# A change to a kernel

A Trainium2 kernel in Tile for eight cores. Each change is traced through the code before it is run; then its result is given, and at the end why.

## The inputs

From the reference program:

~~~python
kernel_name = 'mk_adj_resnorm_d1_adj_r2_8c29f2'
_drawn_inputs = setup_float32
def setup_float32(seed: int=0):
    np.random.seed(seed)
    _w = jnp.asarray
    def _rec_inputs():
        import jax
        import jax.numpy as jnp
        _gk = jax.random.key(0)
        x = -0.000929 + 1 * jax.random.normal(jax.random.fold_in(_gk, 1), (1354, 128), jnp.float32)
        _a = jax.random.bernoulli(jax.random.fold_in(_gk, 2), 0.00295421, (1354, 1354))
        _af = _a.astype(jnp.float32)
        adj = _af
        return (x, adj)
    x, adj = _rec_inputs()
    def _L0_gnn_setup():
        import jax, jax.numpy as jnp
        import numpy as np
        N = 4096
        F_IN = 128
        FILTERS = 128
        EDGE_PROB = 0.004
        key = jax.random.key(0)
        k_x, k_a, k_w1, k_w2, k_w3 = jax.random.split(key, 5)
        x = jax.random.normal(k_x, (N, F_IN), dtype=jnp.float32)
        A = (jax.random.uniform(k_a, (N, N)) < EDGE_PROB).astype(jnp.float32)
        scale = 1.0 / np.sqrt(F_IN)
        W1 = jax.random.normal(k_w1, (F_IN, FILTERS), dtype=jnp.float32) * scale
        W2 = jax.random.normal(k_w2, (F_IN, FILTERS), dtype=jnp.float32) * scale
        W3 = jax.random.normal(k_w3, (F_IN, FILTERS), dtype=jnp.float32) * scale
        return {'x': x, 'A': A, 'W1': W1, 'W2': W2, 'W3': W3}
    _L0_gnn_all = _L0_gnn_setup()
    _L0_gnn_in = {k: v for k, v in _L0_gnn_all.items() if k in ('W1', 'W2', 'W3')}
    del _L0_gnn_all
    return {'x': x, 'adj': adj, 'L0_gnn_W1': _L0_gnn_in['W1'], 'L0_gnn_W2': _L0_gnn_in['W2'], 'L0_gnn_W3': _L0_gnn_in['W3']}
def setup_float32(seed=0):
    import zlib
    import numpy as np
    out = dict(_drawn_inputs(seed))
    spreads = {}
    factors = {}
    for name, (base, spread) in spreads.items():
        noise = np.random.default_rng([zlib.crc32(name.encode()), seed]).standard_normal(out[name].shape)
        drawn = base * np.exp(spread * noise) if base else spread * noise
        out[name] = jnp.asarray(drawn.astype(out[name].dtype))
    for name, factor in factors.items():
        out[name] = (out[name] * factor).astype(out[name].dtype)
    return out
def setup_inputs():
    return {k: jnp.asarray(v).astype(jnp.bfloat16) for k, v in setup_float32(0).items()}
~~~

## The kernel

This version passes the check below.

~~~python
import concourse.bass as bass
from concourse import mybir
N, F, C = 1354, 128, 8
J = (6, 5)
Q = (15, 16)
R = (Q[0] * J[0], Q[1] * J[1])
START = (0, N - C * R[1])
K = (START[1] // J[0], C * Q[1])
OFF = (0, 128)
W = 256
H = (0, 64, F)
BF = mybir.dt.bfloat16
FP = mybir.dt.float32
PSUM = bass.MemoryType.PSUM
GROUPS = [list(range(C))]
LOCAL = 13
def input_shard_spec():
    return {}
def kernel(tc, ins, outs):
    nc = tc.nc
    x, adj = ins["x"], ins["adj"]
    w = [ins["L0_gnn_W%d" % i] for i in (1, 2, 3)]
    out = outs[0]
    ACT = mybir.ActivationFunctionType
    ALU = mybir.AluOpType
    EN = mybir.EngineType
    AX = mybir.AxisListType
    def rows(src, c):
        return src[START[c]:START[c] + C * R[c], :]
    with (
        tc.sbuf_pool(name="sb", bufs=1) as sb,
        tc.tile_pool(name="pa", bufs=1, space=PSUM) as pa,
    ):
        wz = sb.tile([128, 512], BF, name="wz")
        ar = [sb.tile([R[t], N], BF, name="ar%d" % t) for t in range(2)]
        xs = [sb.tile([C * Q[c], J[c], F], BF, name="xs%d" % c) for c in range(2)]
        sel = [sb.tile([C * Q[c], Q[c]], BF, name="sel%d" % c) for c in range(2)]
        wt = [sb.tile([F, F], BF, name="w%d" % i) for i in range(3)]
        wc = [sb.tile([F, F], BF, name="wc%d" % i) for i in range(3)]
        at = [sb.tile([128, J[c], W], BF, name="at%d" % c) for c in range(2)]
        xt = [sb.tile([F, 128], BF, name="xt%d" % t) for t in range(2)]
        yp = [[sb.tile([R[t], H[h + 1] - H[h]], BF, name="yp%d_%d" % (t, h)) for h in range(2)] for t in range(2)]
        gp = [[sb.tile([C * Q[t], J[t], H[h + 1] - H[h]], BF, name="gp%d_%d" % (t, h)) for h in range(2)]
              for t in range(2)]
        gat = [[[sb.tile([C * Q[t], J[t], H[h + 1] - H[h]], BF, name="g%d_%d_%d" % (s, t, h)) for h in range(2)]
                for t in range(2)] for s in range(2)]
        y = [[[sb.tile([R[t], H[h + 1] - H[h]], BF, name="y%d_%d_%d" % (s, t, h)) for h in range(2)]
              for t in range(2)] for s in range(2)]
        yo = [sb.tile([R[t], F], BF, name="yo%d" % t) for t in range(2)]
        go = [sb.tile([C * Q[t], J[t], F], BF, name="go%d" % t) for t in range(2)]
        def tiles(src, c):
            return rows(src, c).rearrange("(m k) f -> m k f", k=J[c])
        nc.scalar.dma_start(out=xs[0][:], in_=tiles(x, 0))
        nc.scalar.dma_start(out=xs[1][:], in_=tiles(x, 1))
        nc.scalar.dma_start(out=wt[2][:], in_=w[2][:, :])
        pid = nc.sync.partition_id()
        base = [nc.s_assert_within(pid * R[t], 0, (C - 1) * R[t]) for t in range(2)]
        def own(src, t):
            return rows(src, t)[bass.ds(base[t], R[t]), :]
        cut = 128 * J[0]
        nc.sync.dma_start(out=ar[0][:, 0:cut], in_=own(adj, 0)[:, 0:cut])
        nc.sync.dma_start(out=ar[0][:, cut:N], in_=own(adj, 0)[:, cut:N])
        nc.sync.dma_start(out=ar[1][:], in_=own(adj, 1))
        ident = sb.tile([128, 128], BF, name="ident")
        nc.gpsimd.memset(ident[:], 0.0)
        masked = nc.gpsimd.affine_select(
            out=ident[:], in_=ident[:], compare_op=ALU.not_equal, fill=1.0, base=0,
            pattern=[[-1, 128]], channel_multiplier=1)
        pads = []
        for t in range(2):
            for u in range(2):
                pads.append(nc.gpsimd.memset(at[t][:, :, OFF[u] + R[u] - R[u] % 2:OFF[u] + 128], 0.0))
            pads.append(nc.gpsimd.memset(xt[t][:, R[t] - R[t] % 2:128], 0.0))
        w2_load = nc.gpsimd.dma_start(out=wt[1][:], in_=w[1][:, :])
        w1_load = nc.gpsimd.dma_start(out=wt[0][:], in_=w[0][:, :])
        chain = [masked] + pads + [w2_load, w1_load]
        for sooner, later in zip(chain, chain[1:]):
            tc.add_manual_dep(later.ins, sooner.ins.name, mybir.DependencyInfo(
                mybir.DependencyClass.NoSync, mybir.DependencyReason.SCHED_ONLY), reason="needed in this order")
        ws = [sb.tile([F, 1], FP, name="ws%d" % i) for i in range(3)]
        def minus_mean(i):
            wj = sb.tile([F, F], BF, name="wj%d" % i)
            nc.vector.tensor_scalar(wj[:], wt[i][:], -1.0 / F, None, op0=ALU.mult, op1=ALU.add, accum_out=ws[i][:])
        def center(i):
            nc.vector.tensor_scalar(wc[i][:], wt[i][:], ws[i][:], 1.0 / 3, op0=ALU.add, op1=ALU.mult)
        pwarm = pa.tile([128, 512], FP, name="f")
        def warm(n, width=128):
            for _ in range(n):
                nc.tensor.matmul(pwarm[:, 0:width], wz[:, 0:128], wz[:, 0:width], start=True, stop=True)
        shared = [gp[t][h][:] for h in range(2) for t in range(2)] + [gat[s][t][h][:] for s in range(2) for t in range(2) for h in range(2)] + [go[t][:] for t in range(2)]
        with (
            tc.manual_schedule(engines={EN.PE, EN.DVE, EN.Activation}),
            tc.collective(replica_groups=GROUPS, sems=len(shared), shared_outs=shared) as cc,
        ):
            def bcast(sem, dst, src, pattern, held=None, **sizes):
                inc = cc.remote_dma_broadcast_einops(
                    dst, src, remote_sem=cc.sems[sem], local_sem=cc.sems[LOCAL], repeat=pattern, sizes=sizes)
                sources.append(src)
                earlier, trigger = trigger_of.get(0), cc.last_trigger
                trigger_of[0] = trigger
                if earlier is not None:
                    tc.add_manual_dep(trigger.ins, earlier.ins.name, mybir.DependencyInfo(
                        mybir.DependencyClass.NoSync, mybir.DependencyReason.SCHED_ONLY), reason="pieces leave in this order")
                if held is not None:
                    held.append((inc, dst, trigger))
                    if len(held) < 2:
                        return trigger
                    wait = cc.wait_inc(cc.sems[sem], sum(i for i, _, _ in held), acquire=[d for _, d, _ in held])
                    for _, _, e in held:
                        tc.declare_no_dep(wait.ins, e.ins, reason="the arrival count covers the own rows")
                    return trigger
                wait = cc.wait_inc(cc.sems[sem], inc, acquire=[dst])
                tc.declare_no_dep(wait.ins, trigger.ins, reason="the arrival count covers the own rows")
                if sem >= 11:
                    tc.add_manual_dep(wait.ins, trigger.ins.name, mybir.DependencyInfo(
                        mybir.DependencyClass.NoSync, mybir.DependencyReason.SCHED_ONLY), reason="the send comes first")
                return trigger
            sent = {}
            trigger_of = {}
            sources = []
            def arrived(reader, key):
                tc.declare_no_dep(reader.ins, sent[key].ins, reason="the arrival count covers the own rows")
            def send(s, t, h):
                sent[s, t, h] = bcast(3 + 4 * s + 2 * t + h, gat[s][t][h][:], y[s][t][h][:],
                      "R (q k) f -> S (R q) k f", k=J[t])
            def columns(t, c, k):
                k0 = START[c] + k
                return ar[t][:, k0:k0 + 127 * J[c] + 1:J[c]]
            def turn(t, c, k0, k1, p, copy, between=()):
                n = R[t]
                for k in range(k0, k1):
                    nc.tensor.transpose(p[:, k - k0, 0:n], columns(t, c, k), ident[:n, :n])
                    for step in between:
                        step()
                    between = ()
                copy(at[c][:, k0:k1, OFF[t]:OFF[t] + n], p[:, 0:k1 - k0, 0:n])
            def bank(name):
                return pa.tile([128, 6, 128], BF, name=name)
            def own_features(t):
                p = pa.tile([128, J[t], Q[t]], FP, name="bc"[t])
                for k in range(J[t]):
                    nc.tensor.matmul(p[:, k, :], xs[t][:, k, :], sel[t][:], start=True, stop=True)
                copy = nc.vector.tensor_copy if t else nc.scalar.copy
                copy(xt[t][:, 0:R[t]].rearrange("f (q k) -> f k q", k=J[t]), p[:])
            held = []
            def share(t, h):
                sent["p", t, h] = bcast((t, 2)[h], gp[t][h][:], yp[t][h][:], "R (q k) f -> S (R q) k f",
                                        held=held if h else None, k=J[t])
            def third(t):
                p = pa.tile([128, F], FP, name="de"[t])
                if t == 0:
                    nc.tensor.matmul(p[:], xt[t][:], wt[2][:], start=True, stop=False)
                    nc.tensor.matmul(p[:], xt[t][:], low[:].to_broadcast([F, F]), start=False, stop=True)
                    for h in range(2):
                        nc.scalar.activation(yp[t][h][:], p[0:R[t], H[h]:H[h + 1]], ACT.Copy, scale=1.0 / 3)
                    share(0, 0)
                    return
                nc.tensor.matmul(p[:], xt[t][:], wc[2][:], start=True, stop=True)
                nc.scalar.copy(yp[t][0][:], p[0:R[t], H[0]:H[1]])
                share(1, 0)
                share(0, 1)
                def rest():
                    nc.vector.tensor_copy(yp[t][1][:], p[0:R[t], H[1]:H[2]])
                    share(1, 1)
                return rest
            def product(s, p, order, done, open_groups):
                for c, h, t, *ks in order:
                    f = slice(H[h], H[h + 1])
                    if c == 3:
                        nc.tensor.matmul(p(t, h), xt[t][:], wc[1][:, f], start=False, stop=False)
                        continue
                    for k in range(*(ks or (J[c],))):
                        if s == 0:
                            g, key = gp[c][h][0:K[c], k, :], ("p", c, h)
                        else:
                            g, key = gat[s - 1][c][h][0:K[c], k, :], (s - 1, c, h)
                        mm = nc.tensor.matmul(p(t, h), at[c][0:K[c], k, OFF[t]:OFF[t] + 128], g,
                                              start=not open_groups and c == 0 and k == 0,
                                              stop=(c == 1 and (s < 2 or h == 1) and k == J[c] - 1))
                        arrived(mm, key)
                    if c == 1 and k == J[c] - 1:
                        done(t, h)
            def piece(s, p):
                def leave(t, h):
                    nc.scalar.copy(y[s][t][h][:], p[h][t][0:R[t], :])
                    send(s, t, h)
                return leave
            nc.vector.memset(wz[:], 0.0)
            vid = nc.vector.partition_id()
            junk = sb.tile([128, 1], FP, name="junk")
            nc.vector.memset(junk[:], 1.0)
            nc.scalar.activation(junk[:], junk[:], ACT.Abs_reciprocal_sqrt)
            for c in range(2):
                first = nc.s_assert_within(vid * Q[c], 0, (C - 1) * Q[c])
                nc.vector.tensor_copy(sel[c][:], ident[0:C * Q[c], bass.ds(first, Q[c])])
            level = sb.tile([128, 128], BF, name="level")
            nc.vector.tensor_scalar(level[:], ident[:], -1.0 / F, None, op0=ALU.add)
            low = sb.tile([F, 1], BF, name="low")
            least = sb.tile([F, F], BF, name="least")
            nc.vector.tensor_scalar(least[:], wt[2][:], -1.0 / F, None, op0=ALU.mult, op1=ALU.add, accum_out=low[:])
            warm(5, 512)
            own_features(0)
            warm(1, 512)
            nc.vector.tensor_copy(ws[2][:], low[:])
            own_features(1)
            center(2)
            third(0)
            pf = [pa.tile([128, F], FP, name="gh"[t]) for t in range(2)]
            def residual(t):
                nc.tensor.matmul(pf[t][:], xt[t][:], level[:], start=True, stop=False)
            dve, act = nc.vector.tensor_copy, nc.scalar.copy
            turn(0, 0, 0, 3, bank("a"), dve)
            later = []
            turn(0, 0, 3, 6, bank("b"), act, between=[lambda: later.append(third(1))])
            later[0]()
            turn(0, 1, 0, 3, bank("c"), act)
            minus_mean(1)
            turn(0, 1, 3, 5, bank("f"), dve)
            for h in range(2):
                f = slice(H[h], H[h + 1])
                after = nc.gpsimd.tensor_scalar(wc[1][:, f], wt[1][:, f], ws[1][:], 1.0 / 3, op0=ALU.add, op1=ALU.mult)
                tc.add_manual_dep(after.ins, trigger_of[0].ins.name, mybir.DependencyInfo(
                    mybir.DependencyClass.NoSync, mybir.DependencyReason.SCHED_ONLY), reason="pieces leave in this order")
                trigger_of[0] = after
            turn(1, 0, 0, 3, bank("d"), dve)
            turn(1, 0, 3, 6, bank("e"), act)
            turn(1, 1, 0, 3, bank("a"), dve)
            turn(1, 1, 3, 5, bank("b"), act)
            minus_mean(0)
            center(0)
            p1 = [[pa.tile([128, H[h + 1] - H[h]], FP, name=n) for n in names] for h, names in enumerate(("cd", "fe"))]
            product(0, lambda t, h: p1[h][t][:],
                    [(0, 0, 0), (1, 0, 0, 0, 4), (3, 0, 0), (1, 0, 0, 4, 5), (0, 0, 1), (3, 0, 1), (1, 0, 1),
                     (0, 1, 0), (3, 1, 0), (1, 1, 0), (0, 1, 1), (3, 1, 1), (1, 1, 1)], piece(0, p1), False)
            p2 = [[pa.tile([128, H[h + 1] - H[h]], FP, name=n) for n in names] for h, names in enumerate(("ab", "cd"))]
            for h in range(2):
                for t in range(2):
                    nc.tensor.matmul(p2[h][t][:], xt[t][:], wc[0][:, H[h]:H[h + 1]],
                                     start=True, stop=False)
            product(1, lambda t, h: p2[h][t][:],
                    [(0, 0, 0), (0, 0, 1, 0, 5), (1, 0, 0), (0, 0, 1, 5, 6), (1, 0, 1),
                     (0, 1, 0), (0, 1, 1, 0, 4), (1, 1, 0), (0, 1, 1, 4, 6), (1, 1, 1)], piece(1, p2), True)
            residual(0)
            residual(1)
            def finish(t, h):
                if h == 0:
                    return
                n = R[t]
                sq = sb.tile([n, F], BF, name="sq%d" % t)
                ss = sb.tile([n, 1], FP, name="ss%d" % t)
                nc.scalar.activation(sq[:], pf[t][0:n, :], ACT.Square, scale=F ** -0.5, accum_out=ss[:])
                nc.scalar.activation(ss[:], ss[:], ACT.Abs_reciprocal_sqrt, bias=1e-5)
                nc.vector.tensor_tensor(yo[t][0:n, :], pf[t][0:n, :], ss[:].to_broadcast([n, F]), op=ALU.mult)
                sent[t] = bcast(11 + t, go[t][:], yo[t][:], "R (q k) f -> S (R q) k f", k=J[t])
            product(2, lambda t, h: pf[t][:, H[h]:H[h + 1]],
                    [(0, 0, 0), (0, 0, 1), (1, 0, 1), (1, 0, 0, 0, 4),
                     (0, 1, 1), (1, 0, 0, 4, 5), (1, 1, 1), (0, 1, 0), (1, 1, 0)], finish, True)
            cc.wait_inc(cc.sems[LOCAL], len(sources) * nc.gpsimd.remote_dma_broadcast_local_sem_inc,
                        acquire_for_writing=sources, block_collective=True)
        for c in (1, 0):
            dst = out[START[c]:START[c] + K[c] * J[c], :].rearrange("(m k) f -> m k f", k=J[c])
            store = nc.sync.dma_start(out=dst, in_=go[c][0:K[c]])
            tc.declare_no_dep(store.ins, sent[c].ins, reason="the arrival count covers the own rows")
            tc.add_manual_dep(store.ins, sent[c].ins.name, mybir.DependencyInfo(
                mybir.DependencyClass.NoSync, mybir.DependencyReason.SCHED_ONLY), reason="the send comes first")
~~~

## The check

Each version is built for the chip and then run in the instruction-level simulator with its race detector on. The run must end, and the outputs must be finite and agree with the reference within bounds. A version can fail by a data race, a semaphore race, a deadlock, NaN or inf, wrong values, a read of memory that it has not written, or a refusal by the build. The simulator fills memory that was never written with NaN and refuses most reads of bytes that still belong to an earlier tile. Tile gives a tile its slot at its first write; tiles of one tag take their slots in the order in which the code first writes them, while other ready work may be reordered; a deadlock over slots is found when the kernel is built.

## Change 1, to the kernel above

~~~diff
--- before.py
+++ after.py
@@ -4,6 +4,7 @@
 J = (6, 5)
 Q = (15, 16)
 R = (Q[0] * J[0], Q[1] * J[1])
+CUT = (3, 3)
 START = (0, N - C * R[1])
 K = (START[1] // J[0], C * Q[1])
 OFF = (0, 128)
@@ -13,7 +14,7 @@
 FP = mybir.dt.float32
 PSUM = bass.MemoryType.PSUM
 GROUPS = [list(range(C))]
-LOCAL = 13
+LOCAL = 15
 def input_shard_spec():
     return {}
 def kernel(tc, ins, outs):
@@ -47,7 +48,8 @@
         y = [[[sb.tile([R[t], H[h + 1] - H[h]], BF, name="y%d_%d_%d" % (s, t, h)) for h in range(2)]
               for t in range(2)] for s in range(2)]
         yo = [sb.tile([R[t], F], BF, name="yo%d" % t) for t in range(2)]
-        go = [sb.tile([C * Q[t], J[t], F], BF, name="go%d" % t) for t in range(2)]
+        part = [[(0, CUT[t]), (CUT[t], J[t])] for t in range(2)]
+        go = [[sb.tile([C * Q[t], b - a, F], BF, name="go%d_%d" % (t, a)) for a, b in part[t]] for t in range(2)]
         def tiles(src, c):
             return rows(src, c).rearrange("(m k) f -> m k f", k=J[c])
         nc.scalar.dma_start(out=xs[0][:], in_=tiles(x, 0))
@@ -87,7 +89,7 @@
         def warm(n, width=128):
             for _ in range(n):
                 nc.tensor.matmul(pwarm[:, 0:width], wz[:, 0:128], wz[:, 0:width], start=True, stop=True)
-        shared = [gp[t][h][:] for h in range(2) for t in range(2)] + [gat[s][t][h][:] for s in range(2) for t in range(2) for h in range(2)] + [go[t][:] for t in range(2)]
+        shared = [gp[t][h][:] for h in range(2) for t in range(2)] + [gat[s][t][h][:] for s in range(2) for t in range(2) for h in range(2)] + [go[t][i][:] for t in range(2) for i in range(2)]
         with (
             tc.manual_schedule(engines={EN.PE, EN.DVE, EN.Activation}),
             tc.collective(replica_groups=GROUPS, sems=len(shared), shared_outs=shared) as cc,
@@ -251,15 +253,18 @@
                 nc.scalar.activation(sq[:], pf[t][0:n, :], ACT.Square, scale=F ** -0.5, accum_out=ss[:])
                 nc.scalar.activation(ss[:], ss[:], ACT.Abs_reciprocal_sqrt, bias=1e-5)
                 nc.vector.tensor_tensor(yo[t][0:n, :], pf[t][0:n, :], ss[:].to_broadcast([n, F]), op=ALU.mult)
-                sent[t] = bcast(11 + t, go[t][:], yo[t][:], "R (q k) f -> S (R q) k f", k=J[t])
+                for i, (a, b) in enumerate(part[t]):
+                    sent[t, i] = bcast(11 + 2 * t + i, go[t][i][:], yo[t][:].rearrange("(q k) f -> q k f", k=J[t])[:, a:b, :],
+                                       "R q k f -> S (R q) k f")
             product(2, lambda t, h: pf[t][:, H[h]:H[h + 1]],
                     [(0, 0, 0), (0, 0, 1), (1, 0, 1), (1, 0, 0, 0, 4),
                      (0, 1, 1), (1, 0, 0, 4, 5), (1, 1, 1), (0, 1, 0), (1, 1, 0)], finish, True)
+            for c, i, queue in ((1, 0, nc.gpsimd), (1, 1, nc.sync), (0, 0, nc.gpsimd), (0, 1, nc.sync)):
+                a, b = part[c][i]
+                dst = out[START[c]:START[c] + K[c] * J[c], :].rearrange("(m k) f -> m k f", k=J[c])[:, a:b, :]
+                store = queue.dma_start(out=dst, in_=go[c][i][0:K[c]])
+                tc.declare_no_dep(store.ins, sent[c, i].ins, reason="the arrival count covers the own rows")
+                tc.add_manual_dep(store.ins, sent[c, i].ins.name, mybir.DependencyInfo(
+                    mybir.DependencyClass.NoSync, mybir.DependencyReason.SCHED_ONLY), reason="the send comes first")
             cc.wait_inc(cc.sems[LOCAL], len(sources) * nc.gpsimd.remote_dma_broadcast_local_sem_inc,
                         acquire_for_writing=sources, block_collective=True)
-        for c in (1, 0):
-            dst = out[START[c]:START[c] + K[c] * J[c], :].rearrange("(m k) f -> m k f", k=J[c])
-            store = nc.sync.dma_start(out=dst, in_=go[c][0:K[c]])
-            tc.declare_no_dep(store.ins, sent[c].ins, reason="the arrival count covers the own rows")
-            tc.add_manual_dep(store.ins, sent[c].ins.name, mybir.DependencyInfo(
-                mybir.DependencyClass.NoSync, mybir.DependencyReason.SCHED_ONLY), reason="the send comes first")
~~~

### Trace

1. Hunks in order.
- `CUT = (3, 3)`: new constant, the cut inside `J = (6, 5)`.
- `LOCAL = 15`: index of the local-completion semaphore, was 13.
- `go`: two tiles become four, `go0_0 [120,3,128]`, `go0_3 [120,3,128]`, `go1_0 [128,3,128]`, `go1_3 [128,2,128]`.
- `shared`: lists the four tiles; `sems=len(shared)` follows.
- `finish`: one `bcast` per t becomes two, on semaphores `11 + 2 * t + i`, from a strided view of `yo[t]`.
- Stores: four instead of two, on `nc.gpsimd` and `nc.sync`, moved inside the collective and before the `LOCAL` wait.

2. Semaphore indices. `shared` holds 4 `gp`, 8 `gat` and 4 `go`, so `sems` is 16, with indices 0 to 15. `share` uses `(t, 2)[h]`: 0, 1, 2. `send` uses `3 + 4*s + 2*t + h`: 3 for (0,0,0), 10 for (1,1,1). `finish` uses 11, 12 for t=0 and 13, 14 for t=1. `LOCAL` is 15. No index is shared, except that semaphore 2 is shared on purpose through `held`. If `LOCAL` had stayed 13, it would have met t=1, i=0; the second hunk removes that. The branch `if sem >= 11` still covers exactly the output pieces.

3. Shapes of the sends. For t=0, `yo[0]` is [90,128]; `(q k) f -> q k f` with k=6 gives [15,6,128], and the slices 0:3 and 3:6 give [15,3,128] each. With the eight-replica R, `S (R q) k f` has 120 partitions, 3, 128, which is `go[0][i]`. For t=1, [80,128] gives [16,5,128]; the slices are [16,3,128] and [16,2,128], and the destinations have 128 partitions. q, k and f are all read from the view, so the empty `sizes` leaves nothing undetermined.

4. Is the source view legal? Its second dim steps one partition: dim 0 steps 6 (or 5) rows, and k steps one row. The Trainium skill, on DMA rules, warns that an SBUF-side DMA pattern whose non-leading dim steps whole partitions is mis-addressed by the DGE on the chip, though it builds. The former pattern `R (q k) f -> S (R q) k f` named the same mapping: source partition 6q+k goes to destination partition q, slot k. That split was made inside `remote_dma_broadcast_einops`; now it is made by `rearrange` on the tile before the call. How the builder lowers either is not printed. What is new is that a slice leaves holes between the runs of q. Read as a flat pattern, k=3..5 of q=1 are partitions 9, 10, 11, the rows wanted. This place stays a risk, without a failing line.

5. Values of `go`. Piece i=0 holds k in 0:3 and piece i=1 holds the rest. The store uses `dst = ...rearrange("(m k) f -> m k f", k=J[c])[:, a:b, :]`, so output row 6m+k takes `go[0][i][m, k-a]`. K is (714/6, 128) = (119, 128). For c=0, partitions 0:119 of 120 are stored, rows 0..713; c=1 starts at 714 and writes 640 rows, to 1353. The ranges [0,3) and [3,J) meet without gap or overlap, so every output row is written once. The DRAM runs are 768 bytes, or 512 for the last piece of c=1, contiguous in the last two dims.

6. Can a store read before remote rows land? Each `bcast` for semaphores 11 to 14 makes its own `cc.wait_inc(cc.sems[sem], inc, acquire=[dst])`, and `dst` is the same tile that the store reads. `declare_no_dep(store.ins, sent[c, i].ins)` drops only the edge to that piece's trigger; the edge to the wait's acquire remains. Keys `(c, i)` are set in `finish` for both t. Key collision: `sent[t, i]` uses pairs, while `sent[s, t, h]` and `sent["p", t, h]` are triples, so nothing is overwritten. Own rows are covered by the arrival count, as the reason string says. The per-piece tile means that waiting on one piece never vouches for another.

7. Do two sends of one `yo[t]` conflict? Both only read; the single writer is `tensor_tensor` into `yo[t][0:n, :]`, traced before both. `yo` is not written again. `sources` gains two entries per t: 3 or 4 sends are not dropped anywhere, since `sources.append(src)` is in `bcast` itself. In total 4 + 8 + 4 = 16 sends, so the final wait is for 16 times the local increment, and 16 sends raise `LOCAL`.

8. Cross-core deadlock? `done` comes first for t=1 (at `(1, 1, 1)`), then t=0 (at `(1, 1, 0)`). The trigger chain is therefore (1,0), (1,1), (0,0), (0,1). Each wait follows its own trigger. Suppose Pool sits in the wait for (1,0) before triggering (1,1): that wait needs only (1,0) from the eight cores, and each core reaches that trigger before any later wait. By the same induction every piece arrives. A Pool store for (1,0) ahead of trigger (0,0) needs only arrival of (1,0). No cycle closes.

9. The move before the `LOCAL` wait. Formerly the stores followed the collective's end. The stores read `go` and write `out`; neither is in `sources`. Reading a shared tile inside the collective is already what the matmuls on `gat` do. The stores wait on arrival semaphores, not on `LOCAL`, and `LOCAL` waits on send completions, not on stores. SP and Pool may both issue plain DMAs; no cast occurs if `out` is BF, whose declaration is not printed. Were a cast needed, the former `nc.sync` store would already have broken the rule that casts need SWDGE.

10. Pool DMAs beside remote sends. Pool issues both the triggers and two stores. If descriptors of a later send were prepared before a store on the same ring, order could matter; the preparation is not visible in the printed lines, and the Trainium skill does not say how prepared remote descriptors share the ring with plain ones. In written order all triggers precede the stores, though a ready store could be scheduled earlier.

11. Space: `go` is split into tiles of 768, 768, 768 and 512 bytes, the same sum as 1536 + 1280. PSUM tags are untouched.

12. Weighing. Semaphores, counts, shapes, keys and output coverage all close. The riskiest new access is the read of the split `yo` view with k stepping partitions; it names the same source rows as the earlier einops, and `(R q) k f` matches each tile. Second is Pool's stores among the sends. Each store's read is ordered by `acquire=[dst]`. The forecast is a pass, with remaining doubt on those two builder-dependent places.

Verdict before the run: it passes the check (chance of passing: 66 in 100).

### Result

The version was refused by the build.

~~~text
AssertionError: an SBUF operand that walks partition rows in a dim other than its first is built with AP.rearrange_multi_partition, not passed as a plain AP: AP(tensor=Tile(name='yo1_142', shape=VecI64([128, 128]), dtype=dt.bfloat16, base_partition=0, manual_sbuf_range=None, manual_base_name=None, donated_from=None), offset=0, ap=[[640, 16], [128, 3], [1, 128]], const_val=None, runtime_checks=(), dep_tracking_offset=None)
~~~

## Trying a fix

Step 4 names the risk: the message's [[640, 16], [128, 3], [1, 128]] on yo1_142 is t=1, i=0, whose k steps one row of 128, five rows per q. A plain source is needed, split only by the einops pattern; cutting columns gives that for both t without untested AP.rearrange_multi_partition.

~~~diff
--- before.py
+++ after.py
@@ -5,5 +5,5 @@
 Q = (15, 16)
 R = (Q[0] * J[0], Q[1] * J[1])
-CUT = (3, 3)
+CUT = (64, 64)
 START = (0, N - C * R[1])
 K = (START[1] // J[0], C * Q[1])
@@ -49,6 +49,6 @@
               for t in range(2)] for s in range(2)]
         yo = [sb.tile([R[t], F], BF, name="yo%d" % t) for t in range(2)]
-        part = [[(0, CUT[t]), (CUT[t], J[t])] for t in range(2)]
-        go = [[sb.tile([C * Q[t], b - a, F], BF, name="go%d_%d" % (t, a)) for a, b in part[t]] for t in range(2)]
+        part = [[(0, CUT[t]), (CUT[t], F)] for t in range(2)]
+        go = [[sb.tile([C * Q[t], J[t], b - a], BF, name="go%d_%d" % (t, a)) for a, b in part[t]] for t in range(2)]
         def tiles(src, c):
             return rows(src, c).rearrange("(m k) f -> m k f", k=J[c])
@@ -255,6 +255,6 @@
                 nc.vector.tensor_tensor(yo[t][0:n, :], pf[t][0:n, :], ss[:].to_broadcast([n, F]), op=ALU.mult)
                 for i, (a, b) in enumerate(part[t]):
-                    sent[t, i] = bcast(11 + 2 * t + i, go[t][i][:], yo[t][:].rearrange("(q k) f -> q k f", k=J[t])[:, a:b, :],
-                                       "R q k f -> S (R q) k f")
+                    sent[t, i] = bcast(11 + 2 * t + i, go[t][i][:], yo[t][:, a:b],
+                                       "R (q k) f -> S (R q) k f", k=J[t])
             product(2, lambda t, h: pf[t][:, H[h]:H[h + 1]],
                     [(0, 0, 0), (0, 0, 1), (1, 0, 1), (1, 0, 0, 0, 4),
@@ -262,5 +262,5 @@
             for c, i, queue in ((1, 0, nc.gpsimd), (1, 1, nc.sync), (0, 0, nc.gpsimd), (0, 1, nc.sync)):
                 a, b = part[c][i]
-                dst = out[START[c]:START[c] + K[c] * J[c], :].rearrange("(m k) f -> m k f", k=J[c])[:, a:b, :]
+                dst = out[START[c]:START[c] + K[c] * J[c], :].rearrange("(m k) f -> m k f", k=J[c])[:, :, a:b]
                 store = queue.dma_start(out=dst, in_=go[c][i][0:K[c]])
                 tc.declare_no_dep(store.ins, sent[c, i].ins, reason="the arrival count covers the own rows")
~~~

Each source is now a column slice of yo[t] with one partition dim, passed with the pattern that the y and yp sends already use. The four go tiles hold 768, 768, 640 and 640 bytes, again 2816. Columns 0:64 and 64:128 cover each output row once, and 16 semaphores still serve 16 destinations. The remaining risk is a fault hidden so far: the Pool stores inside the collective, or their order against the triggers. A pass is likelier. Chance of passing: 77 in 100.

The patched version passed the check.

For the check, the patch cures the fault; the patched version was not run on a chip. It gives up the cut over k: each store now writes runs of 64 columns to `out`, though four sends and four stores remain. "A plain source is needed" is too strong, since the message also allows `AP.rearrange_multi_partition`. "16 semaphores still serve 16 destinations" is false: 15 count arrivals, index 2 twice, and one is `LOCAL`.

## Why change 1 failed

The message gives the deciding rule: an operand whose later dim walks partition rows may not be passed as a plain AP. The Trainium skill's SBUF page has a related rule, that a compute engine's operand takes its partitions from dim 0 alone. Before the change `yo[t][:]` was passed as a two-dim operand, and `(q k)` was split by the pattern inside the broadcast call; that protected it.

On a chip. The build refuses this version, so no program exists and nothing reaches a chip.

The trace in hindsight. Step 4 went wrong. It recognised that the view's second dim steps one partition and named the warning, then closed with "This place stays a risk, without a failing line". It treated a split by `rearrange` outside the call as no different from the split in the pattern inside it, and "Read as a flat pattern" uses the very reading that the dim-0 rule rejects. Step 12 then ranked it as the riskiest access and still forecast a pass.

Step 8 supposes that Pool sits in the wait for (1,0). Those `cc.wait_inc` calls lack `block_collective=True`; they execute nothing and hold no engine. Only the `LOCAL` wait blocks.

The second doubt, the Pool stores among the sends in step 10, keeps its queues and its order in the patched version, which passed the check.

To carry over. When an SBUF operand, such as a broadcast's source, becomes a rearranged view of a tile, write out its [step, count] pairs and look for a dim after the first that steps whole partition rows. Such an operand may not be passed as a plain AP: leave the split to the call's pattern, or build the operand with `AP.rearrange_multi_partition`, as the message says. A split made earlier inside the call's pattern does not vouch for the explicit view.
